# A change to a kernel

A Trainium2 kernel in raw Bass. Each change is traced through the code before it is run; then its result is given, and at the end why.

## The inputs

From the reference program:

~~~python
kernel_name = 'mk_audio_tower_d1_tok_audfeat256_r4_931172'
~~~

The reference program's inputs, by name, type and shape:

~~~text
x: float32 [16, 750, 64]
L0_tok_w_real: float32 [64, 64, 16]
L0_tok_w_imag: float32 [64, 64, 16]
L0_tok_phases: float32 [16]
L0_attn_in_W: float32 [128, 64]
L0_attn_in_b: float32 [128]
L0_attn_A_W: float32 [2, 128, 128]
L0_attn_B_W: float32 [2, 128, 128]
L0_attn_B_b: float32 [2, 128]
L0_attn_C_W: float32 [2, 128, 128]
L0_attn_C_b: float32 [2, 128]
L0_attn_D_W: float32 [2, 128, 128]
L0_attn_D_b: float32 [2, 128]
L0_attn_ln_w: float32 [2, 128]
L0_attn_ln_b: float32 [2, 128]
L0_attn_out_W: float32 [64, 128]
L0_attn_out_b: float32 [64]
L0_ffn_W_gat: float32 [64, 16]
L0_ffn_att_src: float32 [4, 4]
L0_ffn_att_dst: float32 [4, 4]
L0_ffn_b_gat: float32 [16]
L0_ffn_ln_gamma: float32 [16]
L0_ffn_ln_beta: float32 [16]
L0_ffn_W1: float32 [4, 64, 128]
L0_ffn_b1: float32 [4, 128]
L0_ffn_W2: float32 [4, 128, 64]
L0_ffn_b2: float32 [4, 64]
L0_ffn_edge_index: int32 [2, 262144]
~~~

## The kernel

This version passes the check below. Parts that the changes do not touch are left out, as marked.

~~~python
import concourse.bass as bass
from concourse import mybir
from contextlib import ExitStack
def audio_tower_program(nc, x_t, conv_wr, conv_wi, phases, in_w, in_b, a_w, b_w, b_b, c_w, c_b, d_w, d_b,
                        ln_w, ln_b, out_w, out_b, w_gat, att_src, att_dst, b_gat, gamma, beta,
                        w1, b1, w2, b2, edges, out):
    fp32, bf16 = mybir.dt.float32, mybir.dt.bfloat16
    u32, i32 = mybir.dt.uint32, mybir.dt.int32
    ALU, ACT, AX = mybir.AluOpType, mybir.ActivationFunctionType, mybir.AxisListType
    ds = bass.ds
    P = 128
    B, T, C, H = 16, 735, 64, 128
    TAPS = 16
    TP = 736
    M = B * T
    MP = B * TP
    NB = MP // P
    XC = 750 * B
    CH = 512
    NC = MP // CH
    HEADS, EXPERTS = 4, 4
# ... lines 22 to 27 stand in the diff
    TI = ET // ITERS
    STEPS = 2 * TP // ITERS
    SC = STEPS * B
    GR, GS = 2, TI // 2
    FAR = float(1 << 23)
    EMPTY = 16383
# ... lines 34 to 40 stand in the diff
    with ctx:
        def sb(name, shape, dt=fp32):
            return ctx.enter_context(nc.sbuf_tensor(name, shape, dt))
        def sem(name):
            return ctx.enter_context(nc.semaphore(name))
        XT = sb("XT", [P, XC])
        X = sb("X", [P, MP])
        HS = sb("HS", [P, B + MP])
# ... lines 49 to 51 left out
        rows = sb("rows", [P, NB, ROW])
        adst = sb("adst", [P, NB, HEADS])
        free_at = [NB * C]
        def in_x(*dims):
# ... lines 56 to 58 left out
            part = X[:, free_at[0]:free_at[0] + n]
# ... lines 60 to 66 left out
        acc = in_x(NB, ROW)
        mx = in_x(NB, HEADS)
        G = in_x(2, SLOTS, ROW)
        small4 = in_x(4, NB, EXPERTS)
# ... lines 71 to 85 left out
        iota = sb("iota", [P, P], bf16)
        ident = sb("ident", [P, P])
        ident_b = sb("ident_b", [P, P], bf16)
        before = sb("before", [P, P])
        ones_row = sb("ones_row", [1, CH])
        mean64 = sb("mean64", [P, P])
        mean128 = sb("mean128", [P, P])
# ... lines 93 to 98 left out
        rank = sb("rank", [P, TI])
        over = sb("over", [P, GS])
        slot_f = sb("slot_f", [P, GS])
        slot_ix = sb("slot_ix", [P, TI], u32)
        src_st = sb("src_st", [P, TI], u32)
# ... lines 104 to 112 stand in the diff
        window = sb("window", [P, 1])
# ... lines 114 to 120 stand in the diff
        s_dve_round = sem("vector_round_step")
        s_round_part = sem("round_index_step")
        s_round_empty = sem("round_table_emptied")
# ... lines 124 to 135 stand in the diff
        small = sb("small", [P, 4, F])
        work = HS[:, F * SLOTS:F * SLOTS + 4 * NB * F].rearrange("p (k n f) -> p k n f", k=4, f=F)
# ... lines 138 to 140 left out
        PIECES = 4
        PN = NB // PIECES
# ... lines 143 to 145 left out
        order = sb("order", [P, EXPERTS])
        bank = [ctx.enter_context(nc.psum_tensor(f"bank{k}", [P, 512], fp32)) for k in range(8)]
# ... lines 148 to 155 left out
        s_dve = sem("vector_step")
# ... lines 157 to 168 left out
        s_ix = sem("slot_indices_ready")
        s_sc = [sem(f"scattered{g}") for g in range(GR)]
        s_bx = sem("scan_input_ready")
# ... lines 172 to 178 stand in the diff
        s_exp = sem("exp_ready")
        s_parked = sem("experts_out_stored")
# ... lines 181 to 183 left out
        class Steps:
            def __init__(self, eng, sem):
                self.eng, self.sem, self.n, self.off, self.loops = eng, sem, 0, None, []
            def did(self, ins):
                ins.then_inc(self.sem, 1)
                self.n += 1
                return ins
            def last(self):
                self.eng.wait_ge(self.sem, self.n if self.off is None else self.off + self.n)
            def link(self, ins):
                self.did(ins)
                self.last()
            def enter(self, off, per):
                self.loops.append((self.off, per, self.n))
                self.off = off
            def leave(self, times):
                self.off, per, at = self.loops.pop()
                assert self.n - at == per, (self.n - at, per)
                self.n = at + times * per
        names = {}
        def ev(name):
            if name not in names:
                names[name] = sem(name)
            return names[name]
        for n in ("conv_ready", "y_ready", "s1_square", "s1_var", "s1_root", "s1_norm",
                  "s1_in", "x1_ready"):
            ev(n)
        for l in range(2):
# ... lines 212 to 218 stand in the diff
            ev(n)
        NPAR = 28
# ... lines 221 to 234 left out
        def over_ranges(eng, iteration, me=None, per=0):
# ... lines 236 to 245 left out
        @block.sync
        def _(sp):
# ... lines 248 to 278 stand in the diff
            for p in range(PIECES):
                sp.wait_ge(ev("out_ready"), p + 1)
# ... lines 281 to 287 left out
            sp.wait_ge(s_out, PIECES * 8 * 16)
        @block.gpsimd
        def _(pool):
# ... lines 291 to 293 left out
            pool.dma_start(ell.rearrange("(p n) o -> p (n o)", p=P), FILL).then_inc(s_ell0, 16)
# ... lines 295 to 311 left out
            link.did(pool.affine_select(out=ident[:, :], in_=ident[:, :], compare_op=ALU.not_equal, fill=1.0,
                                        base=0, pattern=[[-1, P]], channel_multiplier=1))
            link.did(pool.affine_select(out=before[:, :], in_=before[:, :], compare_op=ALU.is_gt, fill=0.0,
                                        base=0, pattern=[[1, P]], channel_multiplier=-1))
# ... lines 316 to 318 left out
            none = pool.alloc_register("none")
            last_slot = pool.alloc_register("last_slot")
            last_row = pool.alloc_register("last_row")
            pool.reg_mov(none, 0)
            pool.wait_ge(s_ell0, 16)
# ... lines 324 to 330 stand in the diff
                                                oob_is_err=False).then_inc(s_sc[g], 16)
            pool.wait_ge(s_deg, 1)
            pool.partition_all_reduce(degrees[:, 1, :], degrees[:, 0, :], P, bass.bass_isa.ReduceOp.max).then_inc(s_deg, 1)
            pool.wait_ge(s_rounds, 1)
            pool.wait_ge(ev("gat_kept"), NC + 1)
# ... lines 336 to 360 stand in the diff
                for k in range(2):
                    pool.wait_ge(s_ga[k], NB // 2 * 16 * SLOTS)
                link.link(pool.memset(FILL, EMPTY))
                with pool.Fori(1, rounds) as r:
                    pool.dma_start(ell.rearrange("(p n) o -> p (n o)", p=P), FILL).then_inc(s_round_empty, 16)
                    pool.wait_ge(s_round_empty, 16)
# ... lines 367 to 373 stand in the diff
                                                    oob_is_err=False).then_inc(s_round_sc, 16)
                        pool.wait_ge(s_round_sc, GS * 16)
# ... lines 376 to 384 stand in the diff
                                                    bass.IndirectOffsetOnAxis(ap=EL[:, 0, s:s + 1], axis=0),
                                                    bounds_check=last_row, oob_is_err=False)\
                                .then_inc(s_round_ga, 16)
# ... lines 388 to 393 stand in the diff
                return v.rearrange("(n o) -> n o", o=1)
# ... lines 395 to 481 left out
            def stage_xn(c, k):
                act.activation(turned_in[k], XT[:, ds(c * CH, CH)], ACT.Copy).then_inc(ev("xn_staged"), 1)
# ... lines 484 to 486 left out
            with act.Fori(1, NC // 2) as i:
                for k in range(2):
                    act.wait_ge(ev("gat_product"), i * 2 + (k - 1))
                    stage_xn(i * 2 + k, k)
            act.wait_ge(ev("gat_product"), NC - 2)
# ... lines 492 to 497 stand in the diff
                act.activation(X[:, ds(c * (4 * C), 4 * C)].rearrange("p (q c) -> p q c", q=4),
                               bank[4][:, :].rearrange("p (q c) -> p q c", q=4)[:, :, 0:C], ACT.Copy)\
                   .then_inc(ev("h1_kept"), 1)
# ... lines 501 to 514 left out
            act.wait_ge(s_rounds, 1)
            rounds = act.value_load(rounds_i[0:1, 0:1], min_val=0, max_val=MAX_ROUNDS)
# ... lines 517 to 526 left out
        def _(dve):
# ... lines 528 to 568 left out
            dve.tensor_tensor(out=cols[C:P, OUT_B:OUT_B + 1], in0=cols[C:P, OUT_B:OUT_B + 1],
                              in1=bank[4][C:P, 2:3], op=ALU.subtract).then_inc(ev("biases_ready"), 1)
            dve.wait_ge(ev("biases_ready"), 1)
            dve.wait_ge(s_edge, 16)
            Nn, Q, R, Z = [X[:, k * ET:(k + 1) * ET] for k in range(4)]
# ... lines 574 to 581 left out
            for side in range(2):
                ids = HS[:, side * ET:(side + 1) * ET].bitcast(i32)
                link(dve.tensor_copy(Nn, ids))
                if side == 0:
                    link(dve.tensor_scalar(Nn, Nn, float(M - 1), None, ALU.min))
                divide(Nn, T, 0.25)
# ... lines 588 to 594 stand in the diff
            did(dve.tensor_copy(dst_lohi[:, 0:ET, 1], Q))
            me.last()
            dve.memset(HS[:, 0:B], 0.0).then_inc(s_prep, 1)
            RECIP = 4
            def reciprocal(root, part, ready, c):
                if 0 <= part < RECIP:
                    if part == 0:
                        dve.wait_ge(ready, c + 1)
                    w = SC // RECIP
                    did(dve.reciprocal(root[:, part * w:part * w + w], root[:, part * w:part * w + w]))
            def s1(c, j):
                reciprocal(s_c, j - S1["V_recip"], ev("s1_root"), c)
                if j == S1["V_norm"]:
                    me.last()
                    dve.tensor_tensor(out=s_n, in0=XT[:, ds(c * SC, SC)], in1=s_c, op=ALU.mult).then_inc(ev("s1_norm"), 1)
# ... lines 610 to 637 left out
            def make_onehot(t, k):
                dve.tensor_tensor(out=onehot[:, k % 8, :, :],
                                  in0=iota[:, :].unsqueeze(1).to_broadcast([P, 2, P]),
                                  in1=dst_lohi[:, ds(t, 1), :].rearrange("p a b -> p (a b)").unsqueeze(2)
                                  .to_broadcast([P, 2, P]), op=ALU.is_equal).then_inc(s_oh, 1)
            def keep_earlier(k):
                dve.tensor_tensor(out=earlier[:, k % 2, :], in0=bank[4 + k % 2][:, 0:P],
                                  in1=before[:, :], op=ALU.mult).then_inc(s_early, 1)
# ... lines 646 to 649 left out
            def iteration(first, i):
                for j in range(TI):
# ... lines 652 to 659 left out
                       .then_inc(s_rk, 1)
                    g = j // GS
# ... lines 662 to 669 stand in the diff
                    if j % GS == GS - 1:
                        dve.wait_ge(s_rk, i * TI + (j + 1))
                        me.last()
# ... lines 673 to 679 stand in the diff
                    beside(first, i, j, stages)
            over_ranges(dve, iteration, me, 5 * GR + RECIP + (RECIP + 1))
# ... lines 682 to 684 left out
            def keep_h(c, k):
                dve.wait_ge(ev("gat_product"), c + 1)
                dve.tensor_scalar(rows[:, ds(c * 4, 4), HEADS:ROW],
                                  bank[4 + k][:, 0:4 * F].rearrange("p (q f) -> p q f", f=F), 1.0, None, ALU.mult)\
                   .then_inc(ev("gat_kept"), 1)
            with dve.Fori(0, NC // 2) as i:
                for k in range(2):
                    keep_h(i * 2 + k, k)
            keep_h(NC - 1, 0)
# ... lines 694 to 700 stand in the diff
            link(dve.tensor_copy(degree[:, 1:2], rounds_i[:, :]))
            link(dve.scalar_tensor_tensor(out=degree[:, 0:1], in0=degree[:, 1:2], scalar=-float(SLOTS),
                                          in1=degree[:, 0:1], op0=ALU.mult, op1=ALU.add))
            link(dve.tensor_scalar(degree[:, 0:1], degree[:, 0:1], 0.0, None, ALU.is_ge))
            dve.tensor_tensor(out=rounds_i[:, :], in0=degree[:, 1:2], in1=degree[:, 0:1], op=ALU.add)\
               .then_inc(s_rounds, 1)
            dve.wait_ge(s_rounds, 1)
            dve.wait_ge(ev("gat_kept"), NC)
            hh = rows[:, :, HEADS:ROW]
# ... lines 710 to 713 left out
            me.last()
            did(dve.tensor_tensor(out=work[:, 0], in0=hh, in1=all_nodes(ATT_S), op=ALU.mult))
# ... lines 716 to 730 stand in the diff
                den = acc[:, ds(b, 1), 0:HEADS].rearrange("p a h -> p (a h)")
# ... lines 732 to 738 stand in the diff
                                              in1=pe_[:, :, :], op0=ALU.mult, op1=ALU.max))
                link(dve.tensor_tensor(out=pe_[:, :, :], in0=pe_[:, :, :],
                                       in1=pmask[:, :].unsqueeze(1).to_broadcast([P, HEADS, SLOTS]),
                                       op=ALU.add))
                link(dve.tensor_reduce(out=small[:, 3, 0:HEADS], in_=pe_[:, :, :], axis=AX.X, op=ALU.max))
                link(dve.tensor_tensor(out=m_new, in0=small[:, 3, 0:HEADS], in1=m_b, op=ALU.max))
                did(dve.tensor_tensor(out=arg, in0=pe_[:, :, :],
                                      in1=m_new.unsqueeze(2).to_broadcast([P, HEADS, SLOTS]),
                                      op=ALU.subtract))
                dve.tensor_tensor(out=parg[:, HK:HK + HEADS], in0=m_b, in1=m_new, op=ALU.subtract)\
                   .then_inc(s_arg, 1)
                dve.wait_ge(s_arg, nth)
                did(dve.tensor_scalar(m_b, m_new, 1.0, None, ALU.mult))
                dve.wait_ge(s_exp, nth)
                pk = pexp[:, 0:HK].rearrange("p (h k) -> p h k", h=HEADS)
                old = pexp[:, HK:HK + HEADS]
                did(dve.tensor_tensor(out=msg.rearrange("p h j k -> p h j k"),
                                      in0=G[:, k, :, HEADS:ROW].rearrange("p k (h j) -> p h j k", h=HEADS),
                                      in1=pk.unsqueeze(2).to_broadcast([P, HEADS, EXPERTS, SLOTS]),
                                      op=ALU.mult))
                did(dve.tensor_reduce(out=s_den, in_=pk, axis=AX.X, op=ALU.add))
                did(dve.tensor_tensor(out=den, in0=den, in1=old, op=ALU.mult))
                did(dve.tensor_tensor(out=num.rearrange("p (h j) -> p h j", h=HEADS),
                                      in0=num.rearrange("p (h j) -> p h j", h=HEADS),
                                      in1=old.unsqueeze(2).to_broadcast([P, HEADS, EXPERTS]), op=ALU.mult))
                me.last()
                did(dve.tensor_reduce(out=s_num, in_=HS[:, 0:F * SLOTS].rearrange("p (f k) -> p f k", k=SLOTS),
                                      axis=AX.X, op=ALU.add))
# ... lines 767 to 779 stand in the diff
                with dve.Fori(1, rounds) as r:
                    per_round = 1 + RG * 5 + NB * ATT_STEPS
                    again.enter((r - 1) * per_round, per_round)
                    again.did(dve.tensor_scalar(window[:, :], window[:, :], float(SLOTS), None, ALU.add))
                    with dve.Fori(0, RG) as g:
                        again.enter((r - 1) * per_round + g * 5, 5)
                        lohi = dst_lohi[:, ds(g * GS, GS), :]
# ... lines 787 to 794 stand in the diff
                                                    ALU.mult))
                        dve.tensor_scalar(rank[:, GS:2 * GS], rank[:, 0:GS], 0.0, FAR, ALU.is_lt, ALU.mult)\
                           .then_inc(s_round_part, 1)
# ... lines 798 to 804 stand in the diff
                        dve.tensor_scalar(slot_f[:, :], slot_f[:, :], -FAR / 2, FAR - 1, ALU.max, ALU.min)\
                           .then_inc(s_round_part, 1)
                        dve.wait_ge(s_round_part, ((r - 1) * RG + g) * 3 + 3)
                        dve.tensor_tensor(out=slot_ix[:, 0:GS], in0=slot_f[:, :], in1=over[:, :], op=ALU.add)\
                           .then_inc(s_round_ix, 1)
# ... lines 810 to 818 stand in the diff
            den_all = acc[:, :, 0:HEADS]
            dve.wait_ge(ev("expert_kept"), 4 * NC)
            sc4 = small4
# ... lines 822 to 832 left out
            dve.tensor_scalar(gm[:, 0, :], gm[:, 0, :], 1.0 / F, None, ALU.mult).then_inc(ev("gate_var"), 1)
# ... lines 834 to 839 left out
            link(dve.tensor_reduce(out=sc4[:, 0], in_=W[0].rearrange("p n (h j) -> p n j h", h=HEADS),
                                   axis=AX.X, op=ALU.add))
# ... lines 842 to 867 left out
            link(dve.tensor_tensor(out=sc4[:, 3], in0=sc4[:, 3],
# ... lines 869 to 880 stand in the diff
                link(dve.tensor_tensor(out=part[:, :, 0, :], in0=part[:, :, 0, :], in1=part[:, :, 1, :], op=ALU.add))
                dve.tensor_tensor(out=h1[:, n0:n0 + PN, :], in0=h1[:, n0:n0 + PN, :], in1=part[:, :, 0, :],
                                  op=ALU.add).then_inc(ev("out_ready"), 1)
        @block.tensor
        def _(pe):
            mm = nc.tensor.matmul
# ... lines 887 to 987 left out
            def gat(c, k):
                pe.wait_ge(ev("xn_staged"), c + 1)
                for q in range(4):
                    last = mm(bank[4 + k][:, q * F:(q + 1) * F], turned_in[k][:, q * P:(q + 1) * P], wgat[:, :],
                              start=True, stop=True)
                last.then_inc(ev("gat_product"), 1)
            pe.wait_ge(s_early, ITERS * TI + 1)
            gat(0, 0)
            gat(1, 1)
            with pe.Fori(1, NC // 2) as i:
                for k in range(2):
                    pe.wait_ge(ev("gat_kept"), i * 2 + (k - 1))
# ... lines 1000 to 1005 stand in the diff
            pe.wait_ge(ev("gat_kept"), NC + 1)
            with pe.Fori(0, NC) as c:
                pe.wait_ge(ev("expert_kept"), c * 4)
                pe.wait_ge(ev("h1_staged"), c + 1)
                for q in range(4):
                    last = nc.tensor.transpose(bank[4][:, q * P:(q + 1) * P], turned_in[0][:, q * P:(q + 1) * P],
                                               ident[:, :])
                last.then_inc(ev("h1_turned"), 1)
                for e in range(EXPERTS):
                    pe.wait_ge(ev("hidden_ready"), c * EXPERTS + e)
                    mm(bank[e][:, :], w1s[:, e, :], XT[:, ds(c * CH, CH)], start=True, stop=True)\
                        .then_inc(ev("hidden_product"), 1)
                pe.wait_ge(ev("hidden_ready"), c * EXPERTS + EXPERTS)
                pe.wait_ge(ev("h1_kept"), c + 1)
                for q in range(4):
                    for e in range(EXPERTS):
                        mm(bank[4 + q][:, e * C:(e + 1) * C], hid[:, e, q * P:(q + 1) * P], w2s[:, e, :],
                           start=True, stop=False)
                        last = mm(bank[4 + q][:, e * C:(e + 1) * C], ones_row[:, 0:P],
# ... lines 1025 to 1032 left out
    P = 128
# ... lines 1034 to 1067 left out
~~~

## The check

Each version is built for the chip and then run in the instruction-level simulator with its race detector on. The run must end, and the outputs must be finite and agree with the reference within bounds. A version can fail by a data race, a semaphore race, a deadlock, NaN or inf, wrong values, a read of memory that it has not written, or a refusal by the build. The simulator fills memory that was never written with NaN and refuses most reads of bytes that still belong to an earlier tile. The race detector takes semaphore waits and drains, with what follows from them, as order. Queue order serves between TensorE's matmuls and transposes, except in the row-tile case below; on another engine it does not order a compute instruction's write after an earlier compute instruction's read, whatever the distance. It also counts as data races, when nothing orders them, two engines on one PSUM bank and 32-partition quadrant, reads included; two matmuls from different row tiles of one tiling mode into one bank and quadrant; and two Pool instructions in which different Q7 cores both read or both write the same 16 partitions, the cores being counted from each operand's start partition. A wait on an engine's compute instruction covers its earlier compute instructions. Most reads of SBUF or PSUM bytes last written under another tensor's name are refused, padding included.

## Change 1, to the kernel above

~~~diff
--- before.py
+++ after.py
@@ -22,6 +22,7 @@
     F = HEADS * EXPERTS
     ROW = HEADS + F
     SLOTS = 40
+    RS = SLOTS + ROW + HEADS
     NE = edges.shape[1] * P // 2
     ET = NE // P
     ITERS = 64
@@ -34,7 +35,10 @@
     EPS = 1e-5
     NONE = -1e30
     assert NC * CH == MP and TI * ITERS == ET and STEPS * ITERS == 2 * TP and SC <= 512
-    ell = nc.dram_tensor("ell", (MP * SLOTS, 1), u32, kind="Internal").ap()
+    ell = nc.dram_tensor("ell", (MP * RS, 1), u32, kind="Internal").ap()
+    ell_rows = ell.rearrange("(m k) o -> m (k o)", k=RS)
+    perm_out = nc.dram_tensor("perm", (MP, 1), u32, kind="Internal").ap()
+    gates_out = nc.dram_tensor("gates", (MP, EXPERTS), fp32, kind="Internal").ap()
     table = nc.dram_tensor("node_rows", (MP, ROW), fp32, kind="Internal").ap()
     experts_out = nc.dram_tensor("experts_out", (P, NB * EXPERTS * C), fp32, kind="Internal").ap()
     ctx = ExitStack()
@@ -104,9 +108,14 @@
         space = sb("space", [P, 5 * SC])
         s_b, s_c, n_b, n_c, s_n = [space[:, k * SC:(k + 1) * SC] for k in range(5)]
         turned_in = [space[:, k * CH:(k + 1) * CH] for k in range(2)]
-        EL = sb("EL", [P, 2, SLOTS], u32)
-        FILL = HS[:, 2 * ET:2 * ET + MP * SLOTS // P].bitcast(u32)
+        EL = sb("EL", [P, 4, RS], u32)
+        EL_f = EL[:, :, :].bitcast(fp32)
+        perm = sb("perm_in", [P, NB + 4], u32)
+        px = sb("px", [P, 4], u32)
+        gate_st = sb("gate_st", [P, 4, EXPERTS])
+        FILL = HS[:, 2 * ET:2 * ET + NB * RS].bitcast(u32)
         CONSTS = 18
+        INIT_STEPS = 4
         ATT_STEPS = 15
         RG = ET // GS
         MAX_ROUNDS = -(-ET * P // SLOTS)
@@ -114,7 +123,6 @@
         degree = sb("degree", [P, 2])
         degrees = sb("degrees", [P, 2, NB])
         block_degree = sb("block_degree", [P, NB], i32)
-        PAIR = 1
         rounds_i = sb("rounds_i", [P, 1], i32)
         s_rounds = sem("rounds_known")
         s_deg = sem("degree_ready")
@@ -124,12 +132,10 @@
         s_round_ix = sem("round_indices_ready")
         s_round_sc = sem("round_scattered")
         s_round_put = sem("round_group_scattered")
-        s_round_go = sem("round_block_wanted")
         s_round_el = sem("round_slots_loaded")
         s_round_ga = sem("round_rows_gathered")
         s_round_rows = sem("round_block_gathered")
-        s_round_used = sem("round_rows_used")
-        past = max(2 * ET + MP * SLOTS // P, F * SLOTS + 4 * NB * F)
+        past = max(2 * ET + NB * RS, F * SLOTS + 4 * NB * F)
         pexp, parg = [HS[:, past + k * HEADS * (SLOTS + 1):past + (k + 1) * HEADS * (SLOTS + 1)] for k in range(2)]
         pmask = sb("pmask", [P, SLOTS])
         pe_ = sb("pe_", [P, HEADS, SLOTS])
@@ -172,7 +178,14 @@
         s_pre = sem("scan_product_ready")
         s_h = sem("state_ready")
         s_tab = sem("table_stored")
-        s_el = [sem(f"slots_loaded{k}") for k in range(2)]
+        s_el = [sem(f"slots_loaded{k}") for k in range(4)]
+        s_self = sem("self_rows_stored")
+        s_px = sem("first_rows_known")
+        s_round_px = sem("round_rows_known")
+        s_perm_ix, s_gate_ix = sem("perm_indices_ready"), sem("gate_indices_ready")
+        s_perm_sc = [sem(f"perm_scattered{k}") for k in range(2)]
+        s_gate_sc = [sem(f"gates_scattered{k}") for k in range(2)]
+        s_perm_in, s_gate_in = sem("perm_loaded"), sem("gates_loaded")
         s_ga = [sem(f"rows_gathered{k}") for k in range(2)]
         s_used = sem("rows_used")
         s_arg = sem("exp_arguments_ready")
@@ -212,7 +225,7 @@
             for n in ("mix", "centered", "square", "var", "root", "norm"):
                 ev(f"l{l}_{n}")
         for n in ("o_product", "h1_ready", "bias_means", "biases_ready", "o_square", "o_var", "o_root", "xn_ready",
-                  "xn_staged", "gat_product", "gat_kept", "h1_staged", "h1_turned", "h1_kept"):
+                  "xn_staged", "gat_product", "gat_kept", "hist_ready", "hist_sums", "sorted", "h1_staged", "h1_turned", "h1_kept"):
             ev(n)
         for n in ("hidden_product", "hidden_ready", "expert_product", "expert_kept", "gate_ready",
                   "gate_root", "gate_var", "gate_arg", "gate_exp", "out_ready"):
@@ -248,31 +261,20 @@
             sp.dma_start(HS[:, 0:2 * ET].bitcast(i32), edges).then_inc(s_edge, 16)
             sp.dma_start(XT[0:C, :], x_t).then_inc(s_x[0], 16)
             sp.dma_start(XT[C:P, 0:XC - B], x_t[:, B:XC]).then_inc(s_x[1], 16)
-            sp.wait_ge(s_ix, GR * ITERS)
-            for g in range(GR):
-                sp.wait_ge(s_sc[g], ITERS * GS * 16)
-            blocks = ell.rearrange("(b p k) o -> b p (k o)", p=P, k=SLOTS)
+            sp.wait_ge(s_perm_ix, NB // 2)
             for k in range(2):
-                sp.dma_start(EL[:, k, :], blocks[k, :, :]).then_inc(s_el[k], 16)
-            with sp.Fori(1, NB // 2) as i:
-                for k in range(2):
-                    sp.wait_ge(s_used, i * 2 + (k - 1))
-                    sp.dma_start(EL[:, k, :], blocks[ds(i * 2 + k, 1), :, :].rearrange("a p k -> (a p) k"))\
-                        .then_inc(s_el[k], 16)
-            sp.wait_ge(s_rounds, 1)
-            rounds = sp.value_load(rounds_i[0:1, 0:1], min_val=0, max_val=MAX_ROUNDS)
-            with sp.If(rounds > 1):
-                sp.wait_ge(s_used, NB)
-                with sp.Fori(1, rounds) as r:
-                    with sp.Fori(0, NB) as b:
-                        sp.wait_ge(s_round_go, (r - 1) * NB + b + 1)
-                        sp.dma_start(EL[:, 0, :], blocks[ds(b, 1), :, :].rearrange("a p k -> (a p) k"))\
-                          .then_inc(s_round_el, 16)
+                sp.wait_ge(s_perm_sc[k], NB // 2 * 16)
+            sp.dma_start(perm[:, 0:NB], perm_out.rearrange("(p b) o -> p (b o)", p=P)).then_inc(s_perm_in, 16)
             def bring(p):
                 sp.dma_start(back[p], experts_out[:, p * PW:(p + 1) * PW]).then_inc(s_back[p % 3], 16)
             sp.wait_ge(s_parked, 16 * NC)
             bring(0)
             bring(1)
+            sp.wait_ge(s_gate_ix, NB // 2)
+            for k in range(2):
+                sp.wait_ge(s_gate_sc[k], NB // 2 * 16)
+            sp.dma_start(small4[:, 1].rearrange("p n e -> p (n e)"), gates_out.rearrange("(p b) e -> p (b e)", p=P))\
+              .then_inc(s_gate_in, 16)
             sp.wait_ge(ev("gate_ready"), 1)
             bring(2)
             h1 = X[:, 0:NB * C].rearrange("p (n c) -> p n c", c=C)
@@ -324,7 +326,7 @@
             with pool.Fori(0, ITERS) as i:
                 for g in range(GR):
                     pool.wait_ge(s_ix, i * GR + (g + 1))
-                    pool.reg_add(last_slot, none, MP * SLOTS - 1)
+                    pool.reg_add(last_slot, none, MP * RS - 1)
                     for u in range(g * GS, g * GS + GS):
                         pool.indirect_dma_start(ell, bass.IndirectOffsetOnAxis(ap=slot_ix[:, u:u + 1], axis=0),
                                                 src_st[:, u:u + 1], None, bounds_check=last_slot,
@@ -336,25 +338,50 @@
             link.did(pool.memset(G[:, :, :, :], 0.0))
             link.last()
             pool.wait_ge(s_tab, 16)
-            def gather(b, k, done):
+            for g in range(GR):
+                pool.wait_ge(s_sc[g], ITERS * GS * 16)
+            pool.wait_ge(s_self, 32)
+            def scatter_all(to, data, ready, done):
+                with pool.Fori(0, NB // 4) as c:
+                    for h in range(2):
+                        pool.wait_ge(ready, c * 2 + (h + 1))
+                        pool.reg_add(last_row, none, MP - 1)
+                        for u in (2 * h, 2 * h + 1):
+                            pool.indirect_dma_start(to, bass.IndirectOffsetOnAxis(ap=slot_ix[:, u:u + 1], axis=0),
+                                                    data(u), None, bounds_check=last_row, oob_is_err=False)\
+                                .then_inc(done[h], 16)
+            scatter_all(perm_out, lambda u: src_st[:, u:u + 1], s_perm_ix, s_perm_sc)
+            def slots_of(ring):
+                pool.indirect_dma_start(EL[:, ring, :], None, ell_rows,
+                                        bass.IndirectOffsetOnAxis(ap=px[:, ring:ring + 1], axis=0),
+                                        bounds_check=last_row, oob_is_err=False).then_inc(s_el[ring], 16)
+            def gather(b, q):
+                k = q % 2
+                if not (isinstance(b, int) and b < 2):
+                    pool.wait_ge(s_used, b - 1)
+                pool.reg_add(last_row, none, MP - 1)
+                slots_of((q + 2) % 4)
+                pool.wait_ge(s_el[q], (b - q) * 4 + 16)
+                pool.reg_add(last_row, none, MP - 1)
                 filled = pool.value_load(block_degree[0:1, ds(b, 1)], min_val=0, max_val=ET * P)
-                for s0 in range(0, SLOTS, PAIR):
-                    with pool.If(filled > s0):
-                        for s in range(s0, s0 + PAIR):
-                            pool.indirect_dma_start(G[:, k, s, :], None, table,
-                                                    bass.IndirectOffsetOnAxis(ap=EL[:, k, s:s + 1], axis=0),
-                                                    bounds_check=last_row, oob_is_err=False).then_inc(done, 16)
+                for s in range(SLOTS):
+                    with pool.If(filled > s):
+                        pool.indirect_dma_start(G[:, k, s, :], None, table,
+                                                bass.IndirectOffsetOnAxis(ap=EL[:, q, s:s + 1], axis=0),
+                                                bounds_check=last_row, oob_is_err=False).then_inc(s_ga[k], 16)
                     with pool.Else():
-                        pool.inc_swdge_sem([done], [16 * PAIR], mode="add")
+                        pool.inc_swdge_sem([s_ga[k]], [16], mode="add")
+            pool.wait_ge(s_px, 1)
             pool.reg_add(last_row, none, MP - 1)
-            for k in range(2):
-                pool.wait_ge(s_el[k], 16)
-                gather(k, k, s_ga[k])
-            with pool.Fori(1, NB // 2) as i:
-                for k in range(2):
-                    pool.wait_ge(s_el[k], i * 16 + 16)
-                    pool.reg_add(last_row, none, MP - 1)
-                    gather(i * 2 + k, k, s_ga[k])
+            for q in range(2):
+                slots_of(q)
+            for q in range(4):
+                gather(q, q)
+            with pool.Fori(1, NB // 4) as i:
+                for q in range(4):
+                    gather(i * 4 + q, q)
+            for q in range(2):
+                pool.wait_ge(s_el[q], NB * 4 + 16)
             pool.wait_ge(s_rounds, 1)
             rounds = pool.value_load(rounds_i[0:1, 0:1], min_val=0, max_val=MAX_ROUNDS)
             with pool.If(rounds > 1):
@@ -367,7 +394,7 @@
                     pool.inc_swdge_sem([s_round_empty], [16], mode="sub")
                     with pool.Fori(0, RG) as g:
                         pool.wait_ge(s_round_ix, (r - 1) * RG + g + 1)
-                        pool.reg_add(last_slot, none, MP * SLOTS - 1)
+                        pool.reg_add(last_slot, none, MP * RS - 1)
                         for u in range(GS):
                             pool.indirect_dma_start(ell, bass.IndirectOffsetOnAxis(ap=slot_ix[:, u:u + 1], axis=0),
                                                     src_st[:, u:u + 1], None, bounds_check=last_slot,
@@ -376,9 +403,13 @@
                         pool.inc_swdge_sem([s_round_sc], [GS * 16], mode="sub")
                         pool.sem_inc(s_round_put, 1)
                     with pool.Fori(0, NB) as b:
-                        pool.wait_ge(s_round_used, (r - 1) * NB + b)
-                        pool.sem_inc(s_round_go, 1)
-                        pool.wait_ge(s_round_el, ((r - 1) * NB + b + 1) * 16)
+                        pool.wait_ge(s_round_px, (r - 1) * NB + b + 1)
+                        pool.reg_add(last_row, none, MP - 1)
+                        pool.indirect_dma_start(EL[:, 0, :], None, ell_rows,
+                                                bass.IndirectOffsetOnAxis(ap=px[:, 0:1], axis=0),
+                                                bounds_check=last_row, oob_is_err=False).then_inc(s_round_el, 16)
+                        pool.wait_ge(s_round_el, 16)
+                        pool.inc_swdge_sem([s_round_el], [16], mode="sub")
                         pool.reg_add(last_row, none, MP - 1)
                         for s in range(SLOTS):
                             pool.indirect_dma_start(G[:, 0, s, :], None, table,
@@ -388,6 +419,7 @@
                         pool.wait_ge(s_round_ga, SLOTS * 16)
                         pool.inc_swdge_sem([s_round_ga], [SLOTS * 16], mode="sub")
                         pool.sem_inc(s_round_rows, 1)
+            scatter_all(gates_out, lambda u: gate_st[:, u, :], s_gate_ix, s_gate_sc)
         @block.scalar
         def _(act):
             def col(v):
@@ -492,6 +524,9 @@
             stage_xn(NC - 1, 0)
             act.wait_ge(ev("gat_kept"), NC + 1)
             act.dma_start(table.rearrange("(b p) f -> p b f", p=P), rows[:, :, :]).then_inc(s_tab, 16)
+            own = ell.rearrange("(p b k) o -> p b (k o)", p=P, k=RS)
+            act.dma_start(own[:, :, SLOTS:SLOTS + ROW], rows[:, :, :].bitcast(u32)).then_inc(s_self, 16)
+            act.dma_start(own[:, :, SLOTS + ROW:RS], adst[:, :, :].bitcast(u32)).then_inc(s_self, 16)
             with act.Fori(0, NC) as c:
                 act.activation(turned_in[0], XT[:, ds(c * CH, CH)], ACT.Copy).then_inc(ev("h1_staged"), 1)
                 act.wait_ge(ev("h1_turned"), c + 1)
@@ -588,7 +623,7 @@
                 link(dve.scalar_tensor_tensor(out=R, in0=R, scalar=float(B), in1=Q, op0=ALU.mult, op1=ALU.add))
                 if side == 0:
                     link(dve.tensor_copy(src_ids[:, :], R))
-            link(dve.tensor_scalar(Z, Nn, float(M), 16384.0, ALU.is_ge, ALU.mult))
+            link(dve.tensor_scalar(Z, Nn, float(M), float(P * 16384), ALU.is_ge, ALU.mult))
             link(dve.tensor_tensor(out=Nn, in0=R, in1=Z, op=ALU.add))
             divide(Nn, P, 0.5)
             link(dve.tensor_copy(dst_lohi[:, 0:ET, 0], R))
@@ -662,8 +697,8 @@
                     part = slice(g * GS, g * GS + GS)
                     if j % GS == GS - 3:
                         lohi = dst_lohi[:, ds(i * TI + g * GS, GS), :]
-                        did(dve.scalar_tensor_tensor(out=slot_f[:, :], in0=lohi[:, :, 1], scalar=float(P),
-                                                     in1=lohi[:, :, 0], op0=ALU.mult, op1=ALU.add))
+                        did(dve.scalar_tensor_tensor(out=slot_f[:, :], in0=lohi[:, :, 0], scalar=float(NB),
+                                                     in1=lohi[:, :, 1], op0=ALU.mult, op1=ALU.add))
                         dve.wait_ge(s_sc[g], i * (GS * 16))
                         did(dve.tensor_scalar(src_st[:, part], src_ids[:, ds(i * TI + g * GS, GS)], 1.0, None,
                                               ALU.mult))
@@ -673,7 +708,7 @@
                         did(dve.tensor_scalar(over[:, :], rank[:, part], float(SLOTS), FAR, ALU.is_ge, ALU.mult))
                         did(dve.tensor_scalar(ranks[:, ds(i * TI + g * GS, GS)], rank[:, part], 1.0, None, ALU.mult))
                         link(dve.scalar_tensor_tensor(out=slot_f[:, :], in0=slot_f[:, :],
-                                                     scalar=float(SLOTS), in1=rank[:, part],
+                                                     scalar=float(RS), in1=rank[:, part],
                                                      op0=ALU.mult, op1=ALU.add))
                         dve.tensor_tensor(out=slot_ix[:, part], in0=slot_f[:, :], in1=over[:, :], op=ALU.add)\
                            .then_inc(s_ix, 1)
@@ -694,7 +729,6 @@
             did(dve.memset(window[:, :], 0.0))
             dve.tensor_copy(degrees[:, 0, :], bank[1][:, 0:NB]).then_inc(s_deg, 1)
             dve.wait_ge(s_deg, 2)
-            did(dve.tensor_copy(block_degree[:, :], degrees[:, 1, :]))
             link(dve.tensor_reduce(out=degree[:, 0:1], in_=degrees[:, 1, :], axis=AX.X, op=ALU.max))
             link(dve.tensor_scalar(degree[:, 0:1], degree[:, 0:1], -1.0, None, ALU.add))
             link(dve.tensor_scalar(rounds_i[:, :], degree[:, 0:1], 0.5, 1.0 / SLOTS, ALU.add, ALU.mult))
@@ -716,15 +750,102 @@
             link(dve.tensor_tensor(out=work[:, 1], in0=hh, in1=all_nodes(ATT_D), op=ALU.mult))
             did(dve.tensor_reduce(out=rows[:, :, 0:HEADS], in_=per_head(work[:, 0]), axis=AX.X, op=ALU.add))
             link(dve.tensor_reduce(out=adst[:, :, :], in_=per_head(work[:, 1]), axis=AX.X, op=ALU.add))
-            did(dve.tensor_copy(acc[:, :, HEADS:ROW], hh))
-            did(dve.memset(acc[:, :, 0:HEADS], 1.0))
-            dve.tensor_tensor(out=mx[:, :, :], in0=rows[:, :, 0:HEADS], in1=adst[:, :, :], op=ALU.add)\
-               .then_inc(ev("gat_kept"), 1)
+            dve.memset(acc[:, :, 0:HEADS], 1.0).then_inc(ev("gat_kept"), 1)
             dve.wait_ge(ev("gat_kept"), NC + 1)
-            link(dve.scalar_tensor_tensor(out=mx[:, :, :], in0=mx[:, :, :], scalar=0.2, in1=mx[:, :, :],
-                                          op0=ALU.mult, op1=ALU.max))
+            at = [0]
+            def scratch(*dims):
+                n = 1
+                for d in dims:
+                    n *= d
+                part = HS[:, at[0]:at[0] + n]
+                at[0] += n
+                assert at[0] <= MP
+                return part if len(dims) == 1 else part.rearrange("p (a b) -> p a b", b=dims[1])
+            K, KP = SLOTS + 1, 64
+            cmp_flat = scratch(NB * NB)
+            cmp = cmp_flat.rearrange("p (a b) -> p a b", b=NB)
+            mask = cmp_flat[:, 0:NB * K].rearrange("p (a k) -> p a k", k=K)
+            over_b = cmp_flat[:, 0:NB * SLOTS].rearrange("p (a k) -> p a k", k=SLOTS)
+            key, comp, ahead, place, quot, fix, node = [scratch(NB) for _ in range(7)]
+            count_up = scratch(P)
+            hist = scratch(KP)
+            more = [scratch(2, 2 * KP) for _ in range(2)]
+            base = scratch(K)
+            def over_nodes(v, n):
+                return v.unsqueeze(1).to_broadcast([P, NB, n])
+            def along(v, n):
+                return v.unsqueeze(2).to_broadcast([P, NB, n])
+            did(dve.memset(hist, 0.0))
+            did(dve.memset(more[0], 0.0))
+            did(dve.memset(more[1], 0.0))
+            did(dve.memset(perm[:, NB:NB + 4], 0))
+            did(dve.tensor_copy(count_up, iota[:, :]))
+            link(dve.tensor_scalar(key, degrees[:, 0, :], float(SLOTS), None, ALU.min))
+            link(dve.scalar_tensor_tensor(out=comp, in0=key, scalar=float(P), in1=count_up[:, 0:NB], op0=ALU.mult,
+                                          op1=ALU.subtract))
+            link(dve.tensor_tensor(out=cmp, in0=over_nodes(comp, NB), in1=along(comp, NB), op=ALU.is_gt))
+            link(dve.tensor_reduce(out=ahead, in_=cmp, axis=AX.X, op=ALU.add))
+            link(dve.tensor_tensor(out=mask, in0=along(key, K), in1=over_nodes(count_up[:, 0:K], K), op=ALU.is_equal))
+            dve.tensor_reduce(out=hist[:, 0:K], in_=mask.rearrange("p a k -> p k a"), axis=AX.X, op=ALU.add)\
+               .then_inc(ev("hist_ready"), 1)
+            dve.wait_ge(ev("hist_sums"), 1)
+            did(dve.tensor_scalar(more[0][:, 0, 0:KP], bank[4][:, 0:KP], float(P), None, ALU.mult))
+            link(dve.tensor_scalar(more[0][:, 1, 0:KP], hist, 1.0, None, ALU.mult))
+            step, now = 1, 0
+            while step < KP:
+                link(dve.tensor_tensor(out=more[1 - now][:, :, 0:KP], in0=more[now][:, :, 0:KP],
+                                       in1=more[now][:, :, step:step + KP], op=ALU.add))
+                step, now = 2 * step, 1 - now
+            total, own = more[now][:, 0, 1:K + 1], more[now][:, 1, 1:K + 1]
+            link(dve.tensor_tensor(out=base, in0=total, in1=own, op=ALU.subtract))
+            link(dve.tensor_tensor(out=base, in0=base, in1=bank[5][:, 0:K], op=ALU.add))
+            link(dve.tensor_tensor(out=mask, in0=mask, in1=over_nodes(base, K), op=ALU.mult))
+            link(dve.tensor_reduce(out=place, in_=mask, axis=AX.X, op=ALU.add))
+            did(dve.tensor_tensor(out=place, in0=place, in1=ahead, op=ALU.add))
+            link(dve.tensor_scalar(comp, count_up[:, 0:NB], float(P), None, ALU.mult))
+            link(dve.tensor_tensor(out=over_b, in0=over_nodes(total[:, 0:SLOTS], SLOTS), in1=along(comp, SLOTS),
+                                   op=ALU.is_gt))
+            link(dve.tensor_reduce(out=fix, in_=over_b, axis=AX.X, op=ALU.add))
+            link(dve.tensor_copy(block_degree[:, :], fix))
+            quot_i = comp.bitcast(i32)
+            link(dve.tensor_scalar(quot_i, place, 0.5, 1.0 / P, ALU.add, ALU.mult))
+            link(dve.tensor_copy(quot, quot_i))
+            link(dve.scalar_tensor_tensor(out=place, in0=quot, scalar=-float(P), in1=place, op0=ALU.mult, op1=ALU.add))
+            link(dve.tensor_scalar(fix, place, 0.0, None, ALU.is_lt))
+            did(dve.tensor_tensor(out=quot, in0=quot, in1=fix, op=ALU.subtract))
+            link(dve.scalar_tensor_tensor(out=place, in0=fix, scalar=float(P), in1=place, op0=ALU.mult, op1=ALU.add))
+            link(dve.scalar_tensor_tensor(out=place, in0=place, scalar=float(NB), in1=quot, op0=ALU.mult, op1=ALU.add))
+            link(dve.tensor_scalar(base[:, 0:1], bank[4][:, KP:KP + 1], float(P * NB), None, ALU.mult))
+            link(dve.tensor_scalar(node, count_up[:, 0:NB], base[:, 0:1], None, ALU.add))
+            def stage_all(indices, data, to, ready, done):
+                with dve.Fori(0, NB // 4) as c:
+                    me.enter(c * 2, 2)
+                    for h in range(2):
+                        dve.wait_ge(done[h], c * 32)
+                        did(dve.tensor_scalar(to[:, 2 * h:2 * h + 2], data[:, ds(c * 4 + 2 * h, 2)], 1.0, None,
+                                              ALU.mult))
+                        me.last()
+                        dve.tensor_scalar(slot_ix[:, 2 * h:2 * h + 2], indices[:, ds(c * 4 + 2 * h, 2)], 1.0, None,
+                                          ALU.mult).then_inc(ready, 1)
+                me.leave(NB // 4)
+            stage_all(place, node, src_st, s_perm_ix, s_perm_sc)
+            dve.wait_ge(s_perm_ix, NB // 2)
+            did(dve.memset(order[:, 0:1], 0.0))
+            me.last()
+            dve.tensor_copy(window[:, :], order[:, 0:1]).then_inc(ev("sorted"), 1)
+            dve.wait_ge(s_perm_in, 16)
+            dve.tensor_copy(px[:, :], perm[:, 0:4]).then_inc(s_px, 1)
+            dve.wait_ge(s_self, 32)
             HK = HEADS * SLOTS
-            def attend(me, b, k, nth):
+            def begin(b, q):
+                a_s, h_s, a_d = [EL_f[:, q, SLOTS + v:SLOTS + v + n] for v, n in ((0, HEADS), (HEADS, F), (ROW, HEADS))]
+                m_b = mx[:, ds(b, 1), :].rearrange("p a h -> p (a h)")
+                did(dve.tensor_scalar(adst[:, ds(b, 1), :].rearrange("p a h -> p (a h)"), a_d, 1.0, None, ALU.mult))
+                did(dve.tensor_scalar(acc[:, ds(b, 1), HEADS:ROW].rearrange("p a f -> p (a f)"), h_s, 1.0, None,
+                                      ALU.mult))
+                link(dve.tensor_tensor(out=m_b, in0=a_s, in1=a_d, op=ALU.add))
+                link(dve.scalar_tensor_tensor(out=m_b, in0=m_b, scalar=0.2, in1=m_b, op0=ALU.mult, op1=ALU.max))
+            def attend(me, b, k, q, nth):
                 did, link = me.did, me.link
                 a_d = adst[:, ds(b, 1), :].rearrange("p a h -> p (a h)")
                 m_b = mx[:, ds(b, 1), :].rearrange("p a h -> p (a h)")
@@ -732,7 +853,7 @@
                 num = acc[:, ds(b, 1), HEADS:ROW].rearrange("p a f -> p (a f)")
                 arg = parg[:, 0:HK].rearrange("p (h k) -> p h k", h=HEADS)
                 m_new, s_den, s_num = small[:, 0, 0:HEADS], small[:, 1, 0:HEADS], small[:, 2, :]
-                did(dve.tensor_scalar(pmask[:, :], EL[:, k, :], float(MP), NONE, ALU.is_ge, ALU.mult))
+                did(dve.tensor_scalar(pmask[:, :], EL[:, q, 0:SLOTS], float(MP), NONE, ALU.is_ge, ALU.mult))
                 link(dve.tensor_tensor(out=pe_[:, :, :], in0=G[:, k, :, 0:HEADS].rearrange("p k h -> p h k"),
                                        in1=a_d.unsqueeze(2).to_broadcast([P, HEADS, SLOTS]), op=ALU.add))
                 link(dve.scalar_tensor_tensor(out=pe_[:, :, :], in0=pe_[:, :, :], scalar=0.2,
@@ -767,13 +888,16 @@
                 link(dve.tensor_tensor(out=den, in0=den, in1=s_den, op=ALU.add))
                 me.did(dve.tensor_tensor(out=num, in0=num, in1=s_num, op=ALU.add))
                 me.last()
-            with dve.Fori(0, NB // 2) as i:
-                me.enter(i * (2 * ATT_STEPS), 2 * ATT_STEPS)
-                for k in range(2):
-                    dve.wait_ge(s_ga[k], i * (16 * SLOTS) + 16 * SLOTS)
-                    attend(me, i * 2 + k, k, i * 2 + (k + 1))
-                    dve.tensor_copy(order[:, 0:1], small[:, 0, 0:1]).then_inc(s_used, 1)
-            me.leave(NB // 2)
+            with dve.Fori(0, NB // 4) as i:
+                me.enter(i * (4 * (ATT_STEPS + INIT_STEPS)), 4 * (ATT_STEPS + INIT_STEPS))
+                for q in range(4):
+                    dve.wait_ge(s_el[q], i * 16 + 16)
+                    begin(i * 4 + q, q)
+                    dve.wait_ge(s_ga[q % 2], i * (32 * SLOTS) + 16 * SLOTS * (q // 2 + 1))
+                    attend(me, i * 4 + q, q % 2, q, i * 4 + (q + 1))
+                    dve.tensor_scalar(px[:, q:q + 1], perm[:, ds(i * 4 + (q + 4), 1)], 1.0, None, ALU.mult)\
+                       .then_inc(s_used, 1)
+            me.leave(NB // 4)
             rounds = dve.value_load(rounds_i[0:1, 0:1], min_val=0, max_val=MAX_ROUNDS)
             with dve.If(rounds > 1):
                 again = Steps(dve, s_dve_round)
@@ -787,8 +911,8 @@
                         dve.wait_ge(s_dve_round, (r - 1) * per_round + 1)
                         dve.wait_ge(s_round_put, (r - 1) * RG + g)
                         again.did(dve.tensor_scalar(src_st[:, 0:GS], src_ids[:, ds(g * GS, GS)], 1.0, None, ALU.mult))
-                        again.did(dve.scalar_tensor_tensor(out=slot_f[:, :], in0=lohi[:, :, 1], scalar=float(P),
-                                                           in1=lohi[:, :, 0], op0=ALU.mult, op1=ALU.add))
+                        again.did(dve.scalar_tensor_tensor(out=slot_f[:, :], in0=lohi[:, :, 0], scalar=float(NB),
+                                                           in1=lohi[:, :, 1], op0=ALU.mult, op1=ALU.add))
                         again.link(dve.tensor_scalar(rank[:, 0:GS], ranks[:, ds(g * GS, GS)], window[:, 0:1], None,
                                                      ALU.subtract))
                         again.did(dve.tensor_scalar(over[:, :], rank[:, 0:GS], float(SLOTS), FAR, ALU.is_ge,
@@ -798,7 +922,7 @@
                         dve.wait_ge(s_round_part, ((r - 1) * RG + g) * 3 + 1)
                         again.link(dve.tensor_tensor(out=over[:, :], in0=over[:, :], in1=rank[:, GS:2 * GS],
                                                      op=ALU.max))
-                        dve.scalar_tensor_tensor(out=slot_f[:, :], in0=slot_f[:, :], scalar=float(SLOTS),
+                        dve.scalar_tensor_tensor(out=slot_f[:, :], in0=slot_f[:, :], scalar=float(RS),
                                                  in1=rank[:, 0:GS], op0=ALU.mult, op1=ALU.add)\
                            .then_inc(s_round_part, 1)
                         dve.wait_ge(s_round_part, ((r - 1) * RG + g) * 3 + 2)
@@ -810,9 +934,9 @@
                     again.leave(RG)
                     with dve.Fori(0, NB) as b:
                         again.enter((r - 1) * per_round + b * ATT_STEPS, ATT_STEPS)
+                        dve.tensor_scalar(px[:, 0:1], perm[:, ds(b, 1)], 1.0, None, ALU.mult).then_inc(s_round_px, 1)
                         dve.wait_ge(s_round_rows, (r - 1) * NB + b + 1)
-                        attend(again, b, 0, r * NB + b + 1)
-                        dve.tensor_copy(order[:, 0:1], small[:, 0, 0:1]).then_inc(s_round_used, 1)
+                        attend(again, b, 0, 0, r * NB + b + 1)
                     again.leave(NB)
                     again.leave(1)
             W = [work[:, k] for k in range(4)]
@@ -869,12 +993,14 @@
                                    in1=gm[:, 3, :].unsqueeze(2).to_broadcast([P, NB, EXPERTS]), op=ALU.mult))
             dve.tensor_tensor(out=sc4[:, 0], in0=sc4[:, 1], in1=sc4[:, 3], op=ALU.add).then_inc(ev("gate_ready"), 1)
             dve.wait_ge(ev("gate_ready"), 1)
+            stage_all(perm, sc4[:, 0], gate_st, s_gate_ix, s_gate_sc)
+            dve.wait_ge(s_gate_in, 16)
             h1 = X[:, 0:NB * C].rearrange("p (n c) -> p n c", c=C)
             for p in range(PIECES):
                 part = back[p].rearrange("p (n e c) -> p n e c", e=EXPERTS, c=C)
                 n0 = p * PN
                 dve.wait_ge(s_back[p % 3], 16 * (p // 3 + 1))
-                link(dve.tensor_tensor(out=part, in0=part, in1=sc4[:, 0, n0:n0 + PN, :].unsqueeze(3)
+                link(dve.tensor_tensor(out=part, in0=part, in1=sc4[:, 1, n0:n0 + PN, :].unsqueeze(3)
                                        .to_broadcast([P, PN, EXPERTS, C]), op=ALU.mult))
                 link(dve.tensor_tensor(out=part[:, :, 0:2, :], in0=part[:, :, 0:2, :], in1=part[:, :, 2:4, :],
                                        op=ALU.add))
@@ -1000,6 +1126,13 @@
                     gat(i * 2 + k, k)
             pe.wait_ge(ev("gat_kept"), NC - 2)
             gat(NC - 1, 0)
+            pe.wait_ge(ev("gat_kept"), NC)
+            pe.wait_ge(ev("hist_ready"), 1)
+            hist = HS[:, NB * NB + 7 * NB + P:NB * NB + 7 * NB + P + 64]
+            mm(bank[4][:, 0:64], mean128[:, :], hist, start=True, stop=True)
+            mm(bank[5][:, 0:64], before[:, :], hist, start=True, stop=True)
+            mm(bank[4][:, 64:65], before[:, :], mean128[:, 0:1], start=True, stop=True).then_inc(ev("hist_sums"), 1)
+            pe.wait_ge(ev("sorted"), 1)
             pe.wait_ge(s_deg, 1)
             pe.wait_ge(s_rk, ITERS * TI)
             pe.wait_ge(s_te, ITERS * TI + 2)
~~~

### Trace

1. Hunks in order.
- `RS = SLOTS + ROW + HEADS` = 40+20+4 = 64. `ell` grows to MP*RS; `ell_rows`, `perm_out`, `gates_out` are new.
- `EL` becomes four rings of RS. `perm`, `px`, `gate_st` are new; `FILL` becomes NB*RS columns; `PAIR` goes.
- `s_round_go` and `s_round_used` go; `s_self`, `s_px`, `s_perm_*`, `s_gate_*`, `hist_*`, `sorted` come.
- SP: waits on `s_sc` and the block loads of `EL` are removed; loads of `perm` and gates are added.
- Pool: `scatter_all`, `slots_of`, and a new `gather` with four rings.
- ACT: two DMAs from `rows` and `adst` into `ell`.
- DVE: node id becomes lo*NB+hi; a counting sort in `HS`; `stage_all` through `slot_ix` and `src_st`; `begin`; the attend loop in fours; gates staged at the end.
- PE: three matmuls into banks 4 and 5, then a wait on `sorted`.

2. Sizes: MP = 11776, NB = 92, NC = 23, NB//4 = 23, F = 16. `scratch` takes cmp 8464, seven of 92 (9108), count_up 128 (9236), hist 64 (9300), two of 256 (9812), base 41 (9853), under 11776. PE's `hist` starts at NB*NB+7*NB+P = 9236, the same place. text replaced: Its columns 41 to 63 were zeroed by an earlier memset.

3. Are the sort results right? `more` yields suffix sums; steps 1 to 32 read up to column 96 of 128. `total[j]` counts nodes with key above j. place = total − own + equal keys in lower partitions + `ahead`, a unique rank. `before` keeps column > partition, so `before.T @ mean128[:,0]` times P*NB gives p*NB if `mean128` holds 1/128, as its name suggests (its fill is left out). Rank b*128+p is turned into p*NB+b, which agrees with the "(p b)" load. `over_b` counts filled slots per block. Values hold.

4. Banks 4 and 5. PE waits `gat_kept` ≥ NC, so `keep_h` has read them. DVE reads them after `hist_sums`, and PE's later transposes sit behind `wait_ge(ev("sorted"), 1)`. No group accumulates across the three `start=True` matmuls, so clearing the bank's bits costs nothing. No conflict here.

5. Rings. `slots_of(0)` runs once at the start and at b = 2, 6, ..., 90: 24 loads, 384 = NB*4+16. For q = 2 there are 23 loads. At b = 2, Pool waits `s_used` ≥ 1, so block 0 is finished and px[:,0] holds block 4. At b = 46 it waits 45, so block 44, the last user of both G[:,0] and ring 0, is done. At b = 91 it waits 90. `perm` is read up to column 95 of 96. Does a later load fill an earlier count? The next load of a ring is issued only after Pool's own `wait_ge(s_el[q], ...)`, so the full increment landed.

6. `s_ga`: q = 0 waits 640, q = 2 waits 1280, and i = 22, q = 3 waits 29440 = 46*640. Step counts: `begin` four, `attend` fifteen, times four equals the `enter` figure. `stage_all` has two `did` per trip and its per is 2. No deadlock arises from these.

7. Layout of the self columns: a_s at 40, h at 44, a_d at 60, matching the two `own` DMAs. `adst` is overwritten in `begin`, after `dve.wait_ge(s_self, 32)`. Later rounds wipe these columns, but `begin` is not called there.

8. `slot_ix` and `src_st` now serve twice before the rounds. Who orders the first `stage_all` write after the last slot scatters? The scatters into `ell` read `src_st[:, u:u + 1]` by DMA and increment `s_sc[g]`. In the main loop DVE waits `s_sc[g]` ≥ i*(GS*16); at i = 63 this is 63*GS*16, which covers iterations 0 to 62. The scatters of iteration 63 over all TI columns still await a waiter.

9. On the DVE path: the wait `s_deg` ≥ 2 is met by Pool's `partition_all_reduce`, which follows those scatters in Pool's program with only `pool.wait_ge(s_deg, 1)` between. That orders their issue, not completion: the Trainium skill's DMA page says only the full completion semaphore shows a DMA has finished. `s_rounds`, `gat_kept` and `hist_sums` come from DVE and PE and, as printed, carry no `s_sc`. Then `stage_all(place, node, src_st, ...)` waits `done[h]` ≥ 0 at c = 0, on the new semaphores `s_perm_sc`, and writes `src_st[:, 0:2]`, then `slot_ix[:, 0:2]`.

10. Could Pool's new wait close it? `pool.wait_ge(s_sc[g], ITERS * GS * 16)` is on Pool. DVE waits on nothing downstream of it until `s_perm_sc` or `s_perm_in`, after the first writes. Before the change, SP waited for full `s_sc` ahead of the `EL` loads, and DVE reused `src_st` only in the rounds, behind `s_ga`. That chain is gone for the new reuse. DVE lines 682 to 684 and 710 to 713 are left out; nothing printed needed a full `s_sc` wait there.

11. A second place of the same kind: ACT writes `own[:, :, SLOTS:...]` into `ell` after `gat_kept` ≥ NC+1, with no `s_sc` wait shown, while the last scatters may be open. Actual slots stay below column 40 of each row, so real bytes are disjoint; whether an indirect destination is treated as the whole tensor is not stated. The first fill of `ell` is ordered, through `s_ell0`, earlier scatters and DVE.

12. Gates: ids from `perm` scatter sorted gates to node order, and `small4[:, 1]` is loaded after all of `s_gate_ix` and `s_gate_sc`; DVE waits `s_gate_in`. `gate_st` reuse waits c*32. By then `slot_ix` is free through `s_perm_sc` (via SP and `s_perm_in`). In the rounds, px[:,0] is rewritten only after `s_round_put`, behind Pool's final `s_el` waits. Both close.

13. Weighing: arithmetic, shapes, rings and banks hold. The remaining fault is the write of `src_st` (and `slot_ix`) by the first `stage_all` trips against reads of the last iteration's scatter DMAs, ordered by no printed wait. In time they lie far apart, so values would likely be right, but a detector that takes waits and drains, not distance in time, as order should report it. A data race is forecast, with doubt for the left-out DVE lines.

Verdict before the run: it fails with a data race (chance of passing: 35 in 100).

### Result

The version failed with a data race.

~~~text
RaceCondition: Single-core race (core 0)
WRITE(src_st) without proper synchronization with prior op READ(src_st) that updates scattered0 to 16144, but this WRITE only waited on scattered0 >= 16128. The prior op is SDMA packets on SWDGE queue 0 (qPoolDynamic) engines 0,1,2,3,4,5,6,7,8,9,10,11,12,13,14,15 (#2017 on engine 0).
Prior Instruction I-152 :  PL DMACopy out=[dt.uint32@ell_set:[[1, 753664], [1, 1]]] in=[dt.uint32@src_st_set:[[32, 128], [1, 1]], dt.uint32@slot_ix_set:[[32, 128], [1, 1]], R[Pool_last_slot]] queue=qPoolDynamic mode=Copy oob_is_err=False cce_op=AluOpType.bypass single_packet=False ant_dge_precooked=False  update:S[scattered0]+=16
Current Instruction I-7021 : DVE TensorScalarPtr out=[dt.uint32@src_st_set:[[32, 128], [1, 2]]] in=[dt.float32@HS_set:R[DVE_tmp_7028][[11792, 128], [1, 2]], 1] op0=AluOpType.mult reverse0=False op1=AluOpType.bypass reverse1=False apply_transpose=False is_tensor_scalar_addr=False is_scalar_tensor_tensor=False is_tensor_tensor_scan=False negate_second_output=False  update:S[vector_step]++1
~~~

## Trying a fix

Steps 8 to 10 found it: the first stage_all write of src_st relies on scattered0 >= 16128, 63 iterations' worth, while I-152's last-iteration scatter raises it to 16144. The full 16384 is needed. A wait before DVE's gat_kept increment also orders ACT's ell stores of step 11.

~~~diff
--- before.py
+++ after.py
@@ -751,4 +751,6 @@
             did(dve.tensor_reduce(out=rows[:, :, 0:HEADS], in_=per_head(work[:, 0]), axis=AX.X, op=ALU.add))
             link(dve.tensor_reduce(out=adst[:, :, :], in_=per_head(work[:, 1]), axis=AX.X, op=ALU.add))
+            for g in range(GR):
+                dve.wait_ge(s_sc[g], ITERS * GS * 16)
             dve.memset(acc[:, :, 0:HEADS], 1.0).then_inc(ev("gat_kept"), 1)
             dve.wait_ge(ev("gat_kept"), NC + 1)
~~~

Both full s_sc counts now precede every stage_all write of src_st and slot_ix, and reach ACT's two stores into ell through gat_kept. Pool issues all counted scatters before it waits for gat_kept, and nothing raises s_sc afterwards, so no deadlock or early count arises. The ring, index and gate code was cut short by the first race and could still hide another fault in code never yet run to its end. Chance of passing: 68 in 100.

The patched version passed the check.

The run confirms that full `s_sc` waits on DVE end the race; the patched version was not run on a chip. The patch cures the fault. Set before the `gat_kept` increment, the waits also hold back the sort and ACT's stores until the last scatters land, an overlap given up; waits just before the first `stage_all` would leave it. That ACT's stores need this order is not proven.

## Why change 1 failed

The deciding rule is from the Trainium skill's DMA page: the order a kernel author has over a DMA is its full completion semaphore. Before the change, SP's full `s_sc` wait ahead of the `EL` loads, and then `s_ga`, protected the next reuse. For `src_st` a chip has no other order here, so a late scatter could send wrong ids; not run, and the long work between makes it improbable.

The trace in hindsight. The forecast was right, and by the real cause; steps 8 to 10 decided it, and they hold. Step 10 rested partly on left-out DVE lines; the message gives the count that DVE had waited for, which settles that doubt. Step 3 took the fill of `mean128` from its name; the pass of the patched version supports it. Step 11's doubt, ACT's `own` writes into `ell` with no `s_sc` wait printed, is closed in the patched version: ACT's wait for `gat_kept` now comes after DVE's full waits. Whether the check would have objected there is not shown; the bytes are disjoint by columns (0 to 39 against 40 to 63).

To carry over. When a change reuses a buffer that looped DMAs read, check that the new write is ordered after the last iteration's full count, by a wait on its own engine or through a chain of waits that reaches it. A wait inside the loop that guards reuse, as here, can stop one iteration short, and a fresh semaphore waited for at 0 orders nothing.
